# A change to a kernel

A Trainium2 kernel in raw Bass. Each change is traced through the code before it is run; then its result is given, and at the end why.

## The inputs

From the reference program:

~~~python
kernel_name = 'mk_adaln_d1_jaxref_r4_15fa87'
_drawn_inputs = setup_inputs
def setup_inputs(seed: int=0):
    np.random.seed(seed)
    _w = jnp.asarray
    def _L0_attn_setup():
        import jax, jax.numpy as jnp
        import numpy as np
        import math
        B, L, D, H = (32, 128, 1024, 32)
        HD = D // H
        key = jax.random.key(seed)
        ks = jax.random.split(key, 9)
        s = 1.0 / math.sqrt(D)
        return {'x': jax.random.normal(ks[0], (B, L, D), jnp.float32), 'Wq': jax.random.normal(ks[1], (D, D), jnp.float32) * s, 'bq': jax.random.normal(ks[2], (D,), jnp.float32) * s, 'Wk': jax.random.normal(ks[3], (D, D), jnp.float32) * s, 'bk': jax.random.normal(ks[4], (D,), jnp.float32) * s, 'Wv': jax.random.normal(ks[5], (D, D), jnp.float32) * s, 'bv': jax.random.normal(ks[6], (D,), jnp.float32) * s, 'Wo': jax.random.normal(ks[7], (D, D), jnp.float32) * s, 'bo': jax.random.normal(ks[8], (D,), jnp.float32) * s}
    _L0_attn_in = _L0_attn_setup()
    def _L0_ffn_setup():
        import jax, jax.numpy as jnp
        import numpy as np
        LORA_SCALE = 16.0 / jnp.sqrt(16.0)
        TOP_K = 2
        key = jax.random.key(seed)
        k1, k2, k3, k4 = jax.random.split(key, 4)
        B_, S, D, O, E, R = (4, 512, 1024, 1024, 4, 16)
        x = jax.random.normal(k1, (B_, S, D), dtype=jnp.float32)
        router_w = jax.random.normal(k2, (E, D), dtype=jnp.float32) * 0.02
        A = jax.random.normal(k3, (E, R, D), dtype=jnp.float32) * 0.02
        B = jax.random.normal(k4, (O,), dtype=jnp.float32)
        B = jax.random.normal(k4, (E, O, R), dtype=jnp.float32) * 0.02
        return {'x': x, 'router_w': router_w, 'A': A, 'B': B}
    _L0_ffn_in = _L0_ffn_setup()
    _L0_c = _w((lambda *s: np.random.randn(*s).astype(np.float32) * 0.05)(4, 1024))
    _L0_wmod = _w((lambda *s: np.random.randn(*s).astype(np.float32) * 0.05)(1024, 6 * 1024) * 1024 ** (-0.5))
    _d = {'L0_attn_x': _L0_attn_in['x'], 'L0_attn_Wq': _L0_attn_in['Wq'], 'L0_attn_bq': _L0_attn_in['bq'], 'L0_attn_Wk': _L0_attn_in['Wk'], 'L0_attn_bk': _L0_attn_in['bk'], 'L0_attn_Wv': _L0_attn_in['Wv'], 'L0_attn_bv': _L0_attn_in['bv'], 'L0_attn_Wo': _L0_attn_in['Wo'], 'L0_attn_bo': _L0_attn_in['bo'], 'L0_ffn_router_w': _L0_ffn_in['router_w'], 'L0_ffn_A': _L0_ffn_in['A'], 'L0_ffn_B': _L0_ffn_in['B'], 'L0_c': _L0_c, 'L0_wmod': _L0_wmod}
    _x0 = _d['L0_attn_x']
    _d['L0_attn_x'] = jax.random.normal(jax.random.fold_in(jax.random.key(seed), 1), (4, 1024, 1024), dtype=_x0.dtype)
    del _x0
    return _d
def setup_inputs(seed=0):
    import zlib
    import numpy as np
    out = dict(_drawn_inputs(seed))
    spreads = {}
    factors = {'L0_attn_bq': 61.738, 'L0_attn_bk': 64.0, 'L0_attn_bv': 6.779, 'L0_attn_bo': 7.477}
    for name, (base, spread) in spreads.items():
        noise = np.random.default_rng([zlib.crc32(name.encode()), seed]).standard_normal(out[name].shape)
        drawn = base * np.exp(spread * noise) if base else spread * noise
        out[name] = jnp.asarray(drawn.astype(out[name].dtype))
    for name, factor in factors.items():
        out[name] = (out[name] * factor).astype(out[name].dtype)
    return out
~~~

## The kernel

This version passes the check below. Parts that the changes do not touch are left out, as marked.

~~~python
from contextlib import ExitStack
import numpy as np
import concourse.bass as bass
from concourse import mybir
F32 = mybir.dt.float32
F32R = mybir.dt.float32r
BF16 = mybir.dt.bfloat16
ALU = mybir.AluOpType
ACT = mybir.ActivationFunctionType
AX = mybir.AxisListType
P = 128
BANK = 512
# ... lines 13 to 15 left out
MASKED = -3.0e38
def wait_apart(eng, sem, value, tally):
    eng.wait_ge(sem, value)
    eng.sem_inc(tally, 1)
class Chain:
    def __init__(self, eng, sem, tally, base=0):
        self.eng, self.sem, self.tally, self.value = eng, sem, tally, base
    def link(self, ins):
        ins.then_inc(self.sem, 1)
        self.value = self.value + 1
        wait_apart(self.eng, self.sem, self.value, self.tally)
def adaln_block(nc, x, Wq, bq, Wk, bk, Wv, bv, Wo, bo, router_w, lora_a, lora_b, c, wmod, out):
    NB, L, D = x.shape
    KT = D // P
    TT = L // P
    HD = D // HEADS
    HG = P // HD
# ... lines 33 to 38 left out
    QK_ROWS = 3 * HD
    SHIFT_ROW = QK_ROWS
# ... lines 41 to 45 left out
    v_tok = nc.dram_tensor("v_tok", [NG, P, TT, P], F32).ap()
# ... lines 47 to 49 left out
    with ExitStack() as top:
        def keep(name, shape, dt=F32):
            return top.enter_context(nc.sbuf_tensor(name, shape, dt))
        ident = keep("ident", [P, P])
# ... lines 54 to 58 left out
        tally = top.enter_context(nc.semaphore("tally"))
        with ExitStack() as early:
            xn = early.enter_context(nc.sbuf_tensor("xn", [P, TT, D], F32))
            x_loaded = [early.enter_context(nc.semaphore(f"x_loaded{i}")) for i in range(QC)]
            def load_x(sp, b):
                half = TT // QC
# ... lines 65 to 70 left out
def prepare(nc, s):
    tally = s["tally"]
    (NB, D, KT, NR, ER, E, R, ident, bias_col, mod1_col, silu_c, down_t, up_t, mod_rows) = (
        s[n] for n in "NB D KT NR ER E R ident bias_col mod1_col silu_c down_t up_t mod_rows".split())
# ... lines 75 to 77 left out
    with ExitStack() as ctx:
        def sb(name, shape, dt=F32):
            return ctx.enter_context(nc.sbuf_tensor(name, shape, dt))
        def sem(name):
            return ctx.enter_context(nc.semaphore(name))
# ... lines 83 to 121 left out
        def _(pool):
            nc.gpsimd.memset(ident[:], 0.0).then_inc(ident_ready, 1)
            pool.wait_ge(ident_ready, 1)
            nc.gpsimd.affine_select(out=ident[:], in_=ident[:], compare_op=ALU.not_equal, fill=1.0, base=0,
                                    pattern=[[-1, P]], channel_multiplier=1).then_inc(ident_ready, 1)
        @block.tensor
        def _(pe):
            pe.wait_ge(ident_ready, 2)
            pe.wait_ge(small_loaded, 16 * (6 + E))
            nc.tensor.transpose(ps_small[:, 0:CB], c_in[:], ident[0:CB, 0:CB])
            nc.tensor.transpose(ps_small[:, P:P + 3 * KT], bias_in[:], ident[0:3 * KT, 0:3 * KT]).then_inc(small_done, 1)
            pe.wait_ge(silu_ready, 1)
            for k in range(KT):
                pe.wait_ge(small_copied, k + 1)
                nc.tensor.transpose(ps_small[:, 0:NR], down_in[:, k * P:(k + 1) * P], ident[0:NR, 0:NR])
                nc.tensor.transpose(ps_small[0:ER, P:2 * P], up_in[:, k], ident[:]).then_inc(small_done, 1)
# ... lines 138 to 145 left out
            nc.tensor.transpose(ps_small[:, 0:MR], mod1_in[:], ident[0:MR, 0:MR]).then_inc(small_done, 1)
# ... lines 147 to 157 left out
        def _(dve):
            chain = Chain(dve, dve_chain, tally)
# ... lines 160 to 171 left out
            for j in range(MC):
                part = slice(32 * j, 32 * j + NB)
                nc.vector.tensor_copy(rows[part], ps_mod[part]).then_inc(rows_ready, 1)
# ... lines 175 to 179 left out
def project(nc, s):
    tally = s["tally"]
    (xn, x_loaded, load_x, NB, L, D, KT, TT, QC, NG, ident, bias_col, mod1_col, silu_c, mod_rows, w_cols, qk_split, v_tok) = (
        s[n] for n in "xn x_loaded load_x NB L D KT TT QC NG ident bias_col mod1_col silu_c mod_rows w_cols qk_split v_tok".split())
# ... lines 184 to 186 left out
    with ExitStack() as ctx:
        def sb(name, shape, dt=F32):
            return ctx.enter_context(nc.sbuf_tensor(name, shape, dt))
        def sem(name):
            return ctx.enter_context(nc.semaphore(name))
        first_stats = sb("first_stats", [P, TT, 2, 6])
        first_mv = sb("first_mv", [P, TT, 2])
        first_rstd = sb("first_rstd", [P, TT])
# ... lines 195 to 197 left out
        minus_half = sb("minus_half", [P, TT])
# ... lines 199 to 208 left out
        v_out = sb("v_out", [P, TT, P])
# ... lines 210 to 245 left out
        def groups(eng, body, *cuts):
            for part, (lo, hi) in enumerate(zip((0,) + cuts, cuts + (KT,))):
                if hi - lo == 1:
                    body(lo, part)
                else:
                    with eng.Fori(lo, hi) as g:
                        body(g, part)
        @block.sync
        def _(sp):
            def keep(n, m):
                wait_apart(sp, w_copied, 3 * n + m + 1, tally)
# ... lines 257 to 263 left out
            def batch(b, first=False, last=False):
                if not last:
                    wait_apart(sp, h_turned, NH * (b + 1), tally)
# ... lines 267 to 269 left out
                def group(g, part):
                    n = b * KT + g
                    def refill(m):
                        if first and part < 2:
                            keep(n + 1, m)
                        if first and part == 0:
                            wait_apart(sp, w_turned, 3 * (n + 1) + m + 1, tally)
                            load_natural(sp, m, g + 2)
                        else:
                            if first and part == 1:
                                sp.wait_ge(w_kept[m], 16 * KT)
                            if last and part > 0:
                                return
                            wait_apart(sp, w_lo_done, 3 * (n + 1) + m + 1, tally)
                            load_weights(sp, m, (g + 2) % KT)
                    wait_apart(sp, v_copied, QC * (n + 2), tally)
# ... lines 286 to 295 left out
                    if last and part < 2:
                        wait_apart(sp, mod_done, g + 1, tally)
# ... lines 298 to 312 left out
        def _(pool):
# ... lines 314 to 318 left out
            def batch(b, first=False, last=False):
                for i in range(NH):
                    half, k = divmod(i, KT)
                    pool.wait_ge(h_hi_done, NH * b + i + 1)
                    cols = slice(half * BANK, (half + 1) * BANK)
                    nc.gpsimd.tensor_tensor(h_lo[:, k, cols], h_full[:, i % 3], h_hi[:, k, cols].bitcast(F32), ALU.subtract).then_inc(h_lo_done, 1)
                def group(g, part):
                    if not (last and part == 1):
                        for m in range(3):
                            weights_lo(b * KT + g + 1, m)
                    if not last:
                        rsqrt((b + 1) * TT + g)
# ... lines 331 to 334 left out
            half = TT // QC
# ... lines 336 to 343 left out
        def _(act):
# ... lines 345 to 347 left out
            def split_hi(n, g, u):
# ... lines 349 to 351 left out
                wait_apart(act, unit_done, UNITS * n + u + 1, tally)
                bias = bias_col[:, bass.ds(ORDER[m] * KT + g, 1)]
                nc.scalar.activation(qk_hi[:, m - 1, ch * BANK:(ch + 1) * BANK], ps_u[u % 2][:], ACT.Identity, bias=bias, scale=1.0).then_inc(hi_done, 1)
            def copy_v(n, ch):
# ... lines 356 to 358 left out
                half = TT // QC
# ... lines 360 to 375 left out
            def batch(b, first=False, last=False):
# ... lines 377 to 380 left out
                def group(g, part):
                    n = b * KT + g
                    copied = first and part == 0
                    more = not (last and part == 1)
# ... lines 385 to 399 left out
        def _(dve):
# ... lines 401 to 403 left out
            def layernorm(tile, t):
                chain = Chain(dve, dve_chain, tally, (tile - TT) * 3)
# ... lines 406 to 413 left out
            def batch(b, first=False, last=False):
                cols = mod1_col[:].rearrange("p (b v k) -> p b v k", b=NB, v=2)
                for i in range(NH):
# ... lines 417 to 419 left out
                    nc.vector.tensor_scalar(h_full[:, i % 3], ps_h[i % 2][:], cols[:, b, 1, k:k + 1], cols[:, b, 0, k:k + 1],
                                            ALU.mult, ALU.add).then_inc(h_full_done, 1)
                with dve.Fori(0, KT) as g:
                    n = b * KT + g
                    for u in range(UNITS):
                        if last and u == UNITS - 1:
                            wait_apart(dve, mod_done, g + 1, tally)
                            for j in range(SEG):
                                part = slice(32 * j, 32 * j + NB)
                                nc.vector.tensor_copy(rows[part, bass.ds(g, 1)], ps_w[part, 0:1]).then_inc(rows_ready, 1)
                        m, ch = divmod(u, QC)
                        bias = bias_col[:, bass.ds(ORDER[m] * KT + g, 1)]
                        if m == 0:
                            dve.wait_ge(unit_done, UNITS * n + u + 1)
                            dve.wait_ge(v_copied, QC * n + ch + 1)
                            nc.vector.tensor_scalar(v_feat[:, ch], ps_u[u % 2][:], bias, None, ALU.add).then_inc(unit_free, 1)
                        else:
                            dve.wait_ge(hi_done, (UNITS - QC) * n + u - QC + 1)
                            part = slice(ch * BANK, (ch + 1) * BANK)
                            nc.vector.scalar_tensor_tensor(qk_lo[:, m - 1, part], ps_u[u % 2][:], bias, qk_hi[:, m - 1, part].bitcast(F32),
                                                           ALU.add, ALU.subtract).then_inc(unit_free, 1)
                    if not last:
                        for i in range(QC):
                            dve.wait_ge(x_loaded[i], 16 * (b + 2))
                        layernorm((b + 1) * TT + g, g)
            half = TT // QC
# ... lines 446 to 462 left out
        def _(pe):
            def turn_w(n, m):
# ... lines 465 to 467 left out
                for k in range(KT):
                    last = nc.tensor.transpose(ps_w[:, k], w_nat[:, m, k * P:(k + 1) * P], ident[:])
# ... lines 470 to 472 left out
            def batch(b, first=False, last=False):
                for i in range(NH):
                    half, k = divmod(i, KT)
                    if k == 0:
                        pe.wait_ge(xn_ready, TT * b + (half + 1) * (TT // QC))
                    pe.wait_ge(h_full_done, NH * b + i + 1)
                    for t in range(BANK // P):
                        done = nc.tensor.transpose(ps_h[i % 2][:, t * P:(t + 1) * P], xn[:, half * (BANK // P) + t, k * P:(k + 1) * P], ident[:])
                    done.then_inc(h_turned, 1)
                def group(g, part):
                    n = b * KT + g
                    turn = first and part == 0
                    def unit(u):
                        m, ch = divmod(u, QC)
                        if ch == 0:
                            pe.wait_ge(w_lo_done, 3 * n + m + 1)
                        if m == 0:
                            wait_apart(pe, h_lo_done, NH * b + KT * (ch + 1) + 3, tally)
                        pe.wait_ge(unit_free, UNITS * n + u + 1)
                        tok = slice(ch * BANK, (ch + 1) * BANK)
                        for k in range(KT):
                            for j, (w, h) in enumerate(((w_hi, h_hi), (w_lo, h_hi), (w_hi, h_lo))):
                                last = nc.tensor.matmul(ps_u[u % 2][:], w[:, m, k], h[:, k, tok], start=k == 0 and j == 0, stop=k == KT - 1 and j == 2)
                        last.then_inc(unit_done, 1)
                    def turn_v(ch):
                        pe.wait_ge(unit_free, UNITS * n + ch + 1 + 2)
                        pe.wait_ge(v_copied, QC * n + ch + 1)
                        for t in range(BANK // P):
                            last = nc.tensor.transpose(ps_v[ch][:, t * P:(t + 1) * P], v_feat[:, ch, t * P:(t + 1) * P], ident[:])
                        last.then_inc(v_turned, 1)
                    unit(0)
                    unit(1)
                    unit(2)
                    turn_v(0)
                    turn_v(1)
                    if turn:
                        turn_w(n + 1, 0)
                    if last:
                        pe.wait_ge(wm_loaded, 16 * (g + 1))
                        wait_apart(pe, rows_ready, SEG * g + SEG, tally)
                        for k in range(KT):
                            for j in range(SEG):
                                done = nc.tensor.matmul(ps_w[32 * j:32 * j + NB, 0], silu_c[:, k], wm[:, k, j * P:(j + 1) * P],
                                                        start=k == 0, stop=k == KT - 1)
                        done.then_inc(mod_done, 1)
                    unit(3)
                    unit(4)
                    if turn:
                        turn_w(n + 1, 1)
                    unit(5)
                    if turn:
                        turn_w(n + 1, 2)
                groups(pe, group, *((KT - 1,) if first else ()))
            pe.sem_inc(rows_ready, SEG)
            batches(pe, batch)
def attend(nc, s):
    tally = s["tally"]
    (L, KT, TT, HD, HG, QC, NG, SCALE, QK_ROWS, SHIFT_ROW, ident, qk_split, v_tok, att_raw, att_sum) = (
        s[n] for n in "L KT TT HD HG QC NG SCALE QK_ROWS SHIFT_ROW ident qk_split v_tok att_raw att_sum".split())
    SLOTS = 4
    CT = BANK // P
    steps = [(ch, j) for ch in reversed(range(QC)) for j in range((ch + 1) * CT)]
    NSTEP = len(steps)
    diagonal = [k for k, (ch, j) in enumerate(steps) if j >= ch * CT]
    full = [k for k, (ch, j) in enumerate(steps) if j < ch * CT]
    ADDS = HG * (len(full) - 1)
    PBUF = 4
    rows = [(i, ch, h) for i in range(TT) for ch in range(i // CT + 1) for h in range(HG)]
    NROW = len(rows)
    ROW_USES = NROW + 1
    HALF = NROW // 2
    ends = [k for k, (ch, j) in enumerate(steps) if j == (ch + 1) * CT - 1]
    assert QC == 2 and full == list(range(PBUF))
    assert NROW == 4 * NSTEP and NG % SLOTS == 0 and NSTEP % PBUF == 0
    def strewn(i, last):
        one = [(1, u) for u in range(HALF, NROW)] if not (last and i + 1 >= SLOTS) else []
        two = [(2, u) for u in range(HALF)] if not (last and i + 2 >= SLOTS) else []
        return one + two[:3] + [(1, NROW)] + two[3:] if one else []
    def order(t, p):
        return ROW_USES * (t + 1) + HALF + p
    with ExitStack() as ctx:
        def sb(name, shape, dt=F32):
            return ctx.enter_context(nc.sbuf_tensor(name, shape, dt))
        def sem(name):
            return ctx.enter_context(nc.semaphore(name))
        q_st = [sb(f"q_st{i}", [SHIFT_ROW + 1, HG, L], F32R) for i in range(SLOTS)]
        k_st = [sb(f"k_st{i}", [SHIFT_ROW + 1, HG, L], F32R) for i in range(SLOTS)]
        v_sb = [sb(f"v_sb{i}", [P, TT, P]) for i in range(SLOTS)]
# ... lines 561 to 568 stand in the diff
        att = sb("att", [P, QC, BANK])
        sums = sb("sums", [P, QC, BANK])
        ps_s = [ctx.enter_context(nc.psum_tensor(f"ps_s{i}", [P, 2, BANK], F32)) for i in range(2)]
        ps_r = [ctx.enter_context(nc.psum_tensor(f"ps_r{i}", [P, BANK], F32)) for i in range(2)]
        first_banks = ps_r + [ps[:, j] for ps in ps_s for j in range(2)]
        FB = len(first_banks)
        ps_o = ctx.enter_context(nc.psum_tensor("ps_o", [P, BANK], F32))
        ps_sum = ctx.enter_context(nc.psum_tensor("ps_sum", [P, BANK], F32))
        const_ready, mask_ready, pool_const = sem("const_ready"), sem("mask_ready"), sem("pool_const")
        qkv_loaded = [sem(f"qkv_loaded{i}") for i in range(SLOTS)]
        slot_free = sem("slot_free")
        row_done, row_free, max_ready, dve_chain = sem("row_done"), sem("row_free"), sem("max_ready"), sem("dve_chain3")
        shift_loaded = [sem(f"shift_loaded{i}") for i in range(SLOTS)]
        score_done, score_free, masked = sem("score_done"), sem("score_free"), sem("masked")
        prob_free, out_free, add_done = sem("prob_free"), sem("out_free"), sem("add_done")
        att_stored = [sem(f"att_stored{i}") for i in range(QC)]
        block = ctx.enter_context(nc.Block())
        def groups(eng, body):
            with eng.Fori(0, NG // SLOTS - 1) as tb:
                for i in range(SLOTS):
                    body(tb, i, False)
            for i in range(SLOTS):
                body(NG // SLOTS - 1, i, True)
        @block.sync
        def _(sp):
            def load(t, slot):
                for place, part in ((0, 0), (1, 1), (2, 0)):
                    sp.dma_start(q_st[slot][place * HD:(place + 1) * HD].bitcast(F32), qk_split[t, part].rearrange("(h d) n -> d h n", d=HD)).then_inc(qkv_loaded[slot], 16)
                for place, part in ((0, 2), (1, 2), (2, 3)):
                    sp.dma_start(k_st[slot][place * HD:(place + 1) * HD].bitcast(F32), qk_split[t, part].rearrange("(h d) n -> d h n", d=HD)).then_inc(qkv_loaded[slot], 16)
                sp.dma_start(v_sb[slot][:], v_tok[t]).then_inc(qkv_loaded[slot], 16)
            def load_shift(slot, before):
                sp.wait_ge(row_free, before + 1 + 2)
                sp.dma_start(q_st[slot][SHIFT_ROW:SHIFT_ROW + 1].bitcast(F32).rearrange("o h n -> o (h n)"),
                             shift[:].bitcast(F32)).then_inc(shift_loaded[slot], 16)
            for t in range(SLOTS - 1):
                load(t, t)
            load_shift(0, NROW)
            def group(tb, i, last):
                t = tb * SLOTS + i
                if not (last and i > 0):
                    sp.wait_ge(slot_free, t + 1)
                    load(t + SLOTS - 1, (i + SLOTS - 1) % SLOTS)
                if not (last and i == SLOTS - 1):
                    load_shift((i + 1) % SLOTS, order(t, strewn(i, last).index((1, NROW))))
                b, g = (tb * SLOTS + i) // KT, (tb * SLOTS + i) % KT
                for n, k in enumerate(ends):
                    ch = steps[k][0]
                    cols = slice(ch * BANK, (ch + 1) * BANK)
                    wait_apart(sp, out_free, 2 * (QC * t + n + 1) + 2, tally)
                    sp.dma_start(att_raw[b, g, :, cols], att[:, ch]).then_inc(att_stored[ch], 16)
                    sp.dma_start(att_sum[b, g, :, cols], sums[::HD, ch]).then_inc(att_stored[ch], 16)
            groups(sp, group)
            for ch in range(QC):
# ... lines 623 to 635 stand in the diff
            pool.wait_ge(const_ready, SLOTS + 1)
            def group(tb, i, last):
                t = tb * SLOTS + i
                def add(k, h, heads):
                    if h == 0:
                        wait_apart(pool, score_free, 2 * NSTEP * t + 2 * (k + 1) + 2, tally)
                    if k > 1:
                        pool.wait_ge(add_done, ADDS * t + HG * (k - 2) + h + heads)
                    part = slice(h, h + heads)
                    so_far = prob[:, 0, part] if k == 1 else added[:, part]
                    nc.gpsimd.tensor_tensor(added[:, part], so_far, prob[:, k % PBUF, part], ALU.add).then_inc(add_done, heads)
                def mask(k):
                    ch, j = steps[k]
                    wait_apart(pool, score_free, 2 * NSTEP * t + 2 * (k + 1) + 2, tally)
                    off = j * P - ch * BANK
                    block_p = prob[:, k % PBUF, :, off:off + P]
                    nc.gpsimd.affine_select(out=block_p, in_=block_p, compare_op=ALU.is_ge, fill=0.0, base=0,
                                            pattern=[[0, HG], [1, P]], channel_multiplier=-1).then_inc(masked, 1)
                for k in full[1:-1]:
                    add(k, 0, HG)
                cuts = iter(((0, 2), (2, 1), (3, 1)))
                for k in diagonal:
                    mask(k)
                    for h, heads in [next(cuts)] if k in diagonal[:3] else []:
                        add(full[-1], h, heads)
            groups(pool, group)
        @block.scalar
        def _(act):
            act.sem_inc(score_free, 2)
            act.sem_inc(out_free, 2)
            for ch in range(QC):
                act.sem_inc(att_stored[ch], 32)
            def copy_out(t, n):
                k = ends[n]
                ch = steps[k][0]
                act.wait_ge(att_stored[ch], 32 * (t + 1))
                act.wait_ge(prob_free, NSTEP * t + k + 1 + PBUF)
                nc.scalar.activation(att[:, ch], ps_o[:], ACT.Copy).then_inc(out_free, 1)
                nc.scalar.activation(sums[:, ch], ps_sum[:], ACT.Copy).then_inc(out_free, 1)
            def group(tb, i, last):
                t = tb * SLOTS + i
                for k, (ch, j) in enumerate(steps):
                    off = max(j * P - ch * BANK, 0)
                    act.wait_ge(prob_free, NSTEP * t + k + 1)
                    if k - PBUF in full:
                        act.wait_ge(add_done, ADDS * t + HG * max(k - PBUF, 1))
                    for pair in range(2):
                        act.wait_ge(score_done, 2 * NSTEP * t + 2 * k + pair + 1)
                        nc.scalar.activation(prob[:, k % PBUF, 2 * pair:2 * pair + 2, off:], ps_s[pair][:, :, off:], ACT.Exp, scale=SCALE).then_inc(score_free, 1)
                    if k - 1 in ends:
                        copy_out(t, ends.index(k - 1))
                copy_out(t, QC - 1)
            groups(act, group)
        @block.vector
        def _(dve):
# ... lines 691 to 701 stand in the diff
                dve.wait_ge(max_ready, n + 1)
            def max_shift(before, bank):
                dve.wait_ge(row_done, before + 1)
                nc.vector.tensor_scalar(shift[:], bank[0:HG * TT, 0:P], -1.0, None, ALU.mult).then_inc(row_free, 1)
            for u in range(NROW):
                max_row(u, u, first_banks[u % FB])
            max_all(0, NROW)
            max_shift(NROW, first_banks[NROW % FB])
            for u in range(HALF):
                max_row(u, ROW_USES + u, first_banks[(ROW_USES + u) % FB])
            def group(tb, i, last):
                t = tb * SLOTS + i
                for p, (ahead, u) in enumerate(strewn(i, last)):
                    bank = ps_r[order(i, p) % 2]
                    if u == NROW:
                        dve.wait_ge(shift_loaded[i], 16 * (tb + 1))
                        max_shift(order(t, p), bank)
                    else:
                        max_row(u, order(t, p), bank)
                    if (ahead, u) == (1, NROW - 1):
                        max_all(t + 1, order(t, p + 1))
            groups(dve, group)
        @block.tensor
# ... lines 725 to 743 stand in the diff
                nc.tensor.transpose(bank[0:HG * TT, 0:P], row_max[:], ident[:]).then_inc(row_done, 1)
            def scores(t, slot, k, pair):
                ch, j = steps[k]
                off = max(j * P - ch * BANK, 0)
                off = min(off, BANK - 2 * P)
                pe.wait_ge(score_free, 2 * NSTEP * t + 2 * k + pair + 1)
                for h in range(2):
                    last = nc.tensor.matmul(ps_s[pair][:, h, off:], k_st[slot][:, 2 * pair + h, j * P:(j + 1) * P],
                                            q_st[slot][:, 2 * pair + h, ch * BANK + off:(ch + 1) * BANK], start=True, stop=True)
                last.then_inc(score_done, 1)
            def weigh(t, slot, k):
                ch, j = steps[k]
                off = max(j * P - ch * BANK, 0)
                if j == 0:
                    pe.wait_ge(out_free, 2 * (QC * t + ends.index(k + (ch + 1) * CT - 1)) + 2)
                if k in diagonal:
                    pe.wait_ge(masked, len(diagonal) * t + diagonal.index(k) + 1)
                else:
                    pe.wait_ge(score_free, 2 * NSTEP * t + 2 * (k + 1) + 2)
                for h in range(HG):
                    part = slice(h * HD, (h + 1) * HD)
                    last = nc.tensor.matmul(ps_o[part, off:], v_sb[slot][:, j, part], prob[:, k % PBUF, h, off:], start=j == 0, stop=k in ends)
                if k in full:
                    last.then_inc(prob_free, 1)
            def add_up(t, k):
                if k in full:
                    return
                ch, j = steps[k]
                off = max(j * P - ch * BANK, 0)
                if k in ends and ch > 0:
                    pe.wait_ge(add_done, ADDS * (t + 1))
                    for h in range(HG):
                        nc.tensor.matmul(ps_sum[h * HD:(h + 1) * HD, :], ones[:], added[:, h], start=False, stop=False)
                for h in range(HG):
                    last = nc.tensor.matmul(ps_sum[h * HD:(h + 1) * HD, off:], ones[:], prob[:, k % PBUF, h, off:], start=j == ch * CT, stop=k in ends)
                last.then_inc(prob_free, 1)
            pe.wait_ge(qkv_loaded[0], 16 * 7)
            for u in range(NROW):
                row(0, u, u, first_banks[u % FB], FB)
            turn_max(0, NROW, first_banks[NROW % FB], FB)
            pe.wait_ge(qkv_loaded[1], 16 * 7)
            for u in range(HALF):
                row(1, u, ROW_USES + u, first_banks[(ROW_USES + u) % FB], FB)
            pe.wait_ge(const_ready, SLOTS + 1)
            pe.wait_ge(row_free, ROW_USES + HALF + 2)
            def group(tb, i, last):
                t = tb * SLOTS + i
                todo = list(enumerate(strewn(i, last)))
                def pass_1():
                    if todo:
                        p, (ahead, u) = todo.pop(0)
                        bank = ps_r[order(i, p) % 2]
                        if u == NROW:
                            turn_max(t + 1, order(t, p), bank)
                        else:
                            slot = (i + ahead) % SLOTS
                            if ahead == 2 and u == 0:
                                pe.wait_ge(qkv_loaded[slot], 16 * 7 * (tb + 1 + (i + 2) // SLOTS))
                            row(slot, u, order(t, p), bank)
                pe.wait_ge(shift_loaded[i], 16 * (tb + 1))
                for k in range(NSTEP):
                    scores(t, i, k, 0)
                    pass_1()
                    if k > 0:
                        weigh(t, i, k - 1)
                    pass_1()
                    scores(t, i, k, 1)
                    pass_1()
                    if k > 0:
                        add_up(t, k - 1)
                    pass_1()
                while todo:
                    pass_1()
                weigh(t, i, NSTEP - 1)
                add_up(t, NSTEP - 1)
                pe.wait_ge(prob_free, NSTEP * (t + 1) + PBUF)
                pe.sem_inc(slot_free, 1)
            groups(pe, group)
def finish(nc, s):
    tally = s["tally"]
    (x, out, bo, NB, L, D, KT, E, R, ER, NR, ident, down_t, up_t, mod_rows, gate_rows, Wo, att_raw, att_sum, att_inv, HD, HG) = (
        s[n] for n in "x out bo NB L D KT E R ER NR ident down_t up_t mod_rows gate_rows Wo att_raw att_sum att_inv HD HG".split())
    T = 2
    CW = T * P
    CPB = L // CW
# ... lines 829 to 834 left out
    with ExitStack() as ctx:
        def sb(name, shape, dt=F32):
            return ctx.enter_context(nc.sbuf_tensor(name, shape, dt))
        def sem(name):
            return ctx.enter_context(nc.semaphore(name))
# ... lines 840 to 910 left out
        def _(sp):
            def load_raw(b, i):
                cols = slice((i % CPB) * CW, (i % CPB + 1) * CW)
                sp.dma_start(at_raw[:], att_raw[b + i // CPB].rearrange("g p n -> p g n")[:, :, cols]).then_inc(at_loaded, 16)
            def load_inv(b, i):
                cols = slice((i % CPB) * CW, (i % CPB + 1) * CW)
                for h in range(HG):
                    src = att_inv[b + i // CPB, :, h, cols].unsqueeze(0).to_broadcast([HD, KT, CW])
# ... lines 919 to 967 left out
            def chunk(b, i, last):
                n = b * CPB + i
                if not (last and i + 3 >= CPB):
                    wait_apart(sp, at_lo_done, n + 3, tally)
                    load_at(b, i + 3)
                wait_apart(sp, out_ready, T * (n + 1), tally)
# ... lines 974 to 976 left out
                if i == CPB - 1 and not last:
                    wait_apart(sp, gates_loaded, 16 * (b + 2), tally)
# ... lines 979 to 983 left out
        def _(pool):
# ... lines 985 to 987 left out
            nc.gpsimd.affine_select(out=lower[:], in_=lower[:], compare_op=ALU.is_gt, fill=0.0, base=0,
# ... lines 989 to 999 left out
            def chunk(b, i, last):
# ... lines 1001 to 1003 left out
                for a in range(T):
# ... lines 1005 to 1007 left out
                    nc.gpsimd.tensor_tensor(delta[:, a], delta[:, a], res[i % 2][:, a], ALU.add).then_inc(out_ready, 1)
            chunks(pool, chunk)
        @block.scalar
        def _(act):
            act.sem_inc(h2_ready, KP)
            cols = mod2_col[:].rearrange("p (b v k) -> p b v k", b=NB, v=2)
# ... lines 1014 to 1025 left out
            def chunk(b, i, last):
                n = b * CPB + i
                for q in range(TG):
                    if q == 0:
                        act.wait_ge(down_done, n + 1)
                    wait_apart(act, turned, TG * n + q + 1, tally)
                    for j in range(KP):
                        k = q * KP + j
                        nc.scalar.activation(h2t[:, k], ps_t[q % TB][:, j * CW:(j + 1) * CW], ACT.Identity,
                                             bias=cols[:, b, 0, k:k + 1], scale=cols[:, b, 1, k:k + 1]).then_inc(h2_ready, 1)
# ... lines 1036 to 1041 left out
        def _(dve):
# ... lines 1043 to 1050 left out
            def residual(b, i, u, chain):
# ... lines 1052 to 1054 left out
                cols = slice(hv * BANK, (hv + 1) * BANK)
# ... lines 1056 to 1059 left out
                nc.vector.tensor_tensor(y, ps_y[u % 2], bo_bc[:, cols], ALU.add).then_inc(y_free, 1)
                wait_apart(dve, y_free, UN * n + u + 1 + 2, tally)
                chain.link(nc.vector.tensor_tensor(y, y, gates_bc[:, 0, bb % 2, cols], ALU.mult))
                if u == 0:
                    dve.wait_ge(res_loaded[i % 2], 16 * (b * (CPB // 2) + i // 2 + 1))
                nc.vector.tensor_tensor(res[i % 2][:, a, cols], res[i % 2][:, a, cols], y, ALU.add).then_inc(x1_ready, 1)
# ... lines 1066 to 1075 left out
            def gates(n, chain):
# ... lines 1077 to 1081 left out
                chain.link(nc.vector.reduce_max(top1[:], lg, AX.X))
# ... lines 1083 to 1086 left out
                chain.link(nc.vector.tensor_tensor(above[:], above[:], equal[:], ALU.add))
                chain.link(nc.vector.reduce_sum(rank[:], above[:], AX.X))
                dve.wait_ge(exp_ready, n + 1)
                chain.link(nc.vector.scalar_tensor_tensor(kept[:], rank[:], 2.0, expo[:], ALU.is_lt, ALU.mult))
                chain.link(nc.vector.reduce_sum(denom[:], kept[:], AX.X))
# ... lines 1092 to 1095 left out
            def experts(b, i, units):
                n = b * CPB + i
                for u in units:
                    a, hv = divmod(u, HV)
                    cols = slice(hv * BANK, (hv + 1) * BANK)
# ... lines 1101 to 1103 left out
                    wait_apart(dve, d_done, UN * n + u + 1, tally)
                    nc.vector.tensor_tensor(delta[:, a, cols], ps_d[u % 2], gates_bc[:, 1, b % 2, cols], ALU.mult).then_inc(d_free, 1)
            def modulation():
                start = Chain(dve, start_chain, tally)
                dve.wait_ge(gate_loaded, 16 * 2 * NB)
                start.link(nc.vector.tensor_scalar(sign[:], gate_in[:], 0.0, 2.0, ALU.is_ge, ALU.mult))
# ... lines 1110 to 1112 left out
                nc.vector.scalar_tensor_tensor(gate_in[:], sign[:], -1.0, mag[:], ALU.add, ALU.mult).then_inc(gate_ready, 1)
# ... lines 1114 to 1133 left out
            chain = Chain(dve, dve_chain, tally)
# ... lines 1135 to 1140 left out
            def chunk(b, i, last):
                n = b * CPB + i
                ahead = not (last and i == CPB - 1)
                chain = Chain(dve, dve_chain, tally, n * (PRO + GATES) + PRO)
# ... lines 1145 to 1163 left out
        def _(pe):
            pe.sem_inc(down_done, 1)
            def project(b, i, u):
# ... lines 1167 to 1171 left out
                tok, cols = slice(a * P, (a + 1) * P), slice(hv * BANK, (hv + 1) * BANK)
                for g in range(KT):
                    for j, (h, w) in enumerate(((at_hi, wo_hi), (at_lo, wo_hi), (at_hi, wo_lo))):
                        last = nc.tensor.matmul(ps_y[u % 2], h[i % 2][:, g, tok], w[:, g, cols], start=g == 0 and j == 0, stop=g == KT - 1 and j == 2)
                last.then_inc(y_done, 1)
            def turn(n):
                pe.wait_ge(xn_ready, T * (n + 1))
                for q in range(TG):
                    if q % TB == 0:
                        pe.wait_ge(h2_ready, KT * n + (q // TB + 1) * KP)
                    for j in range(KP):
                        for a in range(T):
                            k = q * KP + j
                            last = nc.tensor.transpose(ps_t[q % TB][:, j * CW + a * P:j * CW + (a + 1) * P], xn[:, a, k * P:(k + 1) * P], ident[:])
# ... lines 1186 to 1193 left out
            def turn_mid(n):
                wait_apart(pe, mid_ready, n + 1, tally)
                for a in range(T):
                    last = nc.tensor.transpose(ps_l[0:ER, CW + a * P:CW + (a + 1) * P], mid[:, a], ident[:])
# ... lines 1198 to 1204 left out
            for t in range(KT):
                pe.wait_ge(wo_loaded[t], 16)
                pe.wait_ge(wo_lo_done, t + 1)
                for k in range(KT):
                    last = nc.tensor.transpose(ps_wo[t % 2][:, k], wo_in[t][:, k * P:(k + 1) * P], ident[:])
# ... lines 1210 to 1213 left out
            nc.tensor.transpose(ps_l[:, 0:2 * KT * NB], mod2_in[:], ident[0:2 * KT * NB, 0:2 * KT * NB]).then_inc(mod_turned, 1)
# ... lines 1215 to 1239 left out
~~~

## The check

Each version is built for the chip and then run in the instruction-level simulator with its race detector on. The run must end, and the outputs must be finite and agree with the reference within bounds. A version can fail by a data race, a semaphore race, a deadlock, NaN or inf, wrong values, a read of memory that it has not written, or a refusal by the build. The simulator fills memory that was never written with NaN and refuses most reads of bytes that still belong to an earlier tile.

## Change 1, to the kernel above

~~~diff
--- before.py
+++ after.py
@@ -561,8 +561,7 @@
         prob = sb("prob", [P, PBUF, HG, BANK])
         added = sb("added", [P, HG, BANK])
         ones = sb("ones", [P, HD])
-        ident_b = sb("ident_b", [P, P], BF16)
-        mask_b = sb("mask_b", [P, P], BF16)
+        row_mask = sb("row_mask", [P, BANK])
         part_max = sb("part_max", [P, HG * TT, QC])
         row_max = sb("row_max", [P, HG * TT])
         shift = sb("shift", [HG * TT, P], F32R)
@@ -623,13 +622,13 @@
                 sp.wait_ge(att_stored[ch], 32 * (NG + 1))
         @block.gpsimd
         def _(pool):
-            nc.gpsimd.memset(mask_b[:], 0.0).then_inc(pool_const, 1)
-            nc.gpsimd.tensor_copy(ident_b[:], ident[:]).then_inc(mask_ready, 1)
+            nc.gpsimd.memset(row_mask[:], 0.0).then_inc(pool_const, 1)
             pool.wait_ge(pool_const, 1)
-            nc.gpsimd.affine_select(out=mask_b[:], in_=mask_b[:], compare_op=ALU.is_ge, fill=MASKED, base=0,
+            last_block = row_mask[:, BANK - P:BANK]
+            nc.gpsimd.affine_select(out=last_block, in_=last_block, compare_op=ALU.is_ge, fill=MASKED, base=0,
                                     pattern=[[-1, P]], channel_multiplier=1).then_inc(mask_ready, 1)
             nc.gpsimd.memset(ones[:], 1.0).then_inc(const_ready, 1)
-            pool.wait_ge(mask_ready, 2)
+            pool.wait_ge(mask_ready, 1)
             pool.wait_ge(const_ready, 1)
             for i in range(SLOTS):
                 nc.gpsimd.memset(k_st[i][SHIFT_ROW:SHIFT_ROW + 1].bitcast(F32), 1.0).then_inc(const_ready, 1)
@@ -691,11 +690,18 @@
             dve.sem_inc(row_free, 2)
             nc.vector.memset(part_max[:], MASKED).then_inc(dve_chain, 1)
             dve.wait_ge(dve_chain, 1)
+            dve.wait_ge(mask_ready, 1)
             def max_row(u, before, bank):
                 i, ch, h = rows[u]
                 width = min(BANK, (i + 1) * P - ch * BANK)
-                dve.wait_ge(row_done, before + 1)
-                nc.vector.reduce_max(part_max[:, h * TT + i, ch:ch + 1], bank[:, 0:width], AX.X).then_inc(row_free, 1)
+                part = part_max[:, h * TT + i, ch:ch + 1]
+                if ch == i // CT:
+                    wait_apart(dve, row_done, before + 1, tally)
+                    nc.vector.tensor_tensor_reduce(bank[:, 0:width], bank[:, 0:width], row_mask[:, BANK - width:BANK], 1.0, MASKED,
+                                                   ALU.add, ALU.max, part).then_inc(row_free, 1)
+                else:
+                    dve.wait_ge(row_done, before + 1)
+                    nc.vector.reduce_max(part, bank[:, 0:width], AX.X).then_inc(row_free, 1)
             def max_all(n, before):
                 dve.wait_ge(row_free, before + 2)
                 nc.vector.reduce_max(row_max[:], part_max[:], AX.X).then_inc(max_ready, 1)
@@ -725,19 +731,14 @@
         def _(pe):
             pe.sem_inc(prob_free, PBUF)
             pe.sem_inc(slot_free, 1)
-            pe.wait_ge(mask_ready, 2)
             def row(slot, u, before, bank, banks=2):
                 i, ch, h = rows[u]
                 width = min(BANK, (i + 1) * P - ch * BANK)
                 cols = max(width, 2 * P)
-                on_diagonal = ch == i // CT
                 if not (isinstance(before, int) and before < banks):
                     pe.wait_ge(row_free, before - banks + 1 + 2)
-                last = nc.tensor.matmul(bank[:, 0:cols], q_st[slot][0:QK_ROWS, h, i * P:(i + 1) * P],
-                                        k_st[slot][0:QK_ROWS, h, ch * BANK:ch * BANK + cols], start=True, stop=not on_diagonal)
-                if on_diagonal:
-                    last = nc.tensor.matmul(bank[:, width - P:width], ident_b[:], mask_b[:], start=False, stop=True)
-                last.then_inc(row_done, 1)
+                nc.tensor.matmul(bank[:, 0:cols], q_st[slot][0:QK_ROWS, h, i * P:(i + 1) * P],
+                                 k_st[slot][0:QK_ROWS, h, ch * BANK:ch * BANK + cols], start=True, stop=True).then_inc(row_done, 1)
             def turn_max(t, before, bank, banks=2):
                 pe.wait_ge(max_ready, t + 1)
                 pe.wait_ge(row_free, before - banks + 1 + 2)
~~~

### Trace

1. The hunks in order:
 - SBUF: `ident_b` and `mask_b` (BF16, [P, P]) go; `row_mask` (F32, [P, 512]) arrives.
 - Pool: memset of all of `row_mask`, then `affine_select` on its last 128 columns. `mask_ready` now counts 1 instead of 2, and `ident` is no longer copied.
 - DVE: a wait on `mask_ready` 1. `max_row` on diagonal chunks becomes a `tensor_tensor_reduce` in place in the PSUM bank, with its result in `part_max`. Its wait goes through `wait_apart`, which raises `tally`.
 - PE: the wait on `mask_ready` and the second (mask) matmul go. `row` is now a single matmul with `start=True, stop=True`, and `row_done` still rises by 1.

2. Space. The growth is 2048 - 512 = 1536 bytes per partition. The total after the change:
 - `q_st` and `k_st`: 8 x 16384 = 131072.
 - `v_sb`: 16384, giving 147456.
 - `prob`: 32768, giving 180224.
 - `added`: 8192, giving 188416.
 - `ones` 128 and `row_mask` 2048, giving 190592.
 - `part_max` 256, `row_max` 128, `shift` 512, giving 191488.
 - `att` and `sums`: 8192, giving 199680.
 
 The Trainium skill's SBUF page puts usable space near 208 KiB, so about 13,100 bytes remain for tensors kept across phases. `ident` takes 512. The others are on left-out lines. From their names and the input sizes, `down_t` is about 8 x 68 x 4 = 2176 and `up_t` about 4096, and `bias_col`, `mod1_col` and `silu_c` together about 480. That gives roughly 206944, with about 6 KB spare. The kept part is an estimate because its shapes are not printed.

3. Mask contents. `pattern=[[-1, P]], channel_multiplier=1` with base 0 gives p - j. `is_ge` keeps 0 where j <= p and fills -3.0e38 where j > p. Row p is a query and column j a key, so this is the causal mask. Columns 0..383 remain 0 from the memset. The select reads what the memset wrote, and `pool.wait_ge(pool_const, 1)` stands between them, so the cross-core warning for Pool does not bite.

4. Is the mask aligned with the scores for every width?
 - i=0: ch=0, width=128, slice `row_mask[:, 384:512]`, the triangle alone.
 - i=2: width 384, slice 128:512, giving 256 zeros and then the triangle on bank columns 256..383, which are keys 256..383 for queries 256..383. Correct.
 - i=3: width 512, the whole mask.
 - i=4, ch=1: (5)*128 - 512 = 128, the triangle again.
 - i=7, ch=1: 512, the whole mask.
 - i=4..7 with ch=0: 0 != 1, so the `else` branch runs a plain maximum over 512 earlier keys.
 
 The old mask matmul wrote `width - P:width` under the same test, so the masked set matches.

5. Are the unread columns of `cols` a problem? At i=0 the matmul writes 256 columns and DVE reads 128. The other 128 are written and unread. DVE reads no unwritten column, since width <= cols always.

6. Arithmetic. A score plus -3.0e38 stays above -3.4e38, so nothing reaches inf. Scale is 1.0, the start value is MASKED and the reduction is `ALU.max`. Each row has its diagonal key unmasked, so the result is the true row maximum. Adding 0 leaves a score unchanged. Entries of `part_max` that no row writes (i < 4, ch=1) keep the memset value, as `max_all` needs.

7. Operand legality. `bank` is the only PSUM tensor input and `row_mask` is in SBUF, which meets the rule of at most one PSUM input for VectorE on the Trainium skill's PSUM page. The output is fp32 into PSUM, a 4-byte dtype. `part` is [P, 1] fp32 in SBUF. There is one SBUF tensor input, so the two-quadrant hang cannot arise. The arguments read as out, in0, in1, scale, start value, op0, op1, accumulator. The builder's signature is not printed, but the eight values match that reading in type and order. Both kinds of bank, `ps_r[i]` and `ps[:, j]`, accept `[:, 0:width]`.

8. Who orders DVE's new write into the bank?
 - Against the matmul before it: `wait_apart(dve, row_done, before + 1, tally)`. PE alone raises `row_done`, once per use. For u=0 it waits for 1; for u=47 it waits for 48; `turn_max` is use 48 and `max_shift` waits for 49. These counts are unchanged by dropping the second matmul, as only the last one incremented.
 - Against the next matmul: PE waits `row_free` at `before - banks + 1 + 2`. With FB = 6, use 6 waits for 3, which is the seed of 2 plus use 0's increment. That increment sits on the `tensor_tensor_reduce` itself, so it covers both the bank write and the read.
 - In the steady loop with 2 banks, use n waits for n + 1, meaning uses 0..n-2 are free. The bank that use n refills is released.

9. Could the old data or bits left by DVE's write disturb PE? DVE does not alter the written-bits, and the next matmul has `start=True`, which overwrites. `turn_max` is a transpose that overwrites `bank[0:32, 0:128]`, and `max_shift` reads exactly that area. No accumulation crosses.

10. Do `ps_s` banks used at the start stay safe for `scores`? PE waits `row_free` at ROW_USES + HALF + 2 = 49 + 24 + 2 = 75 before the groups, which is all 73 opening uses plus the seed. DVE's writes into them have then finished.

11. `part_max` on one queue. The memset is followed by `dve.wait_ge(dve_chain, 1)`. `max_all(0, 48)` waits `row_free` 50, which is all 48 results plus 2, so every accumulator output has landed. After it, `dve.wait_ge(max_ready, n + 1)` separates its read from the next tensor's writes. Consecutive `max_row` calls write different columns, and each in-place read and write of a bank covers the same elements in the same order.

12. Mask readiness. DVE's first read of `row_mask` comes after `dve.wait_ge(mask_ready, 1)`. The only increment is on the `affine_select`, itself issued after the memset completed, so all 512 columns are covered. PE no longer reads any Pool mask, so its dropped wait protects nothing; its other Pool-written operands, `ones` and the shift row of `k_st`, still have `pe.wait_ge(const_ready, SLOTS + 1)`. The rows `0:QK_ROWS` come under `qkv_loaded`.

13. Leftover counts and deadlock. No printed wait asks for `mask_ready` 2 any longer: Pool asks for 1, after its own increment. Pool reaches that increment without waiting on DVE or PE, so no cycle forms. `tally` gains 32 diagonal rows x 32 groups = 1024 increments and no printed line waits on it. The Trainium skill does not say what ceiling a semaphore has.

14. Weighing. The riskiest new access is DVE's in-place write of a PSUM bank that PE refills. It is closed by `.then_inc(row_free, 1)` on that instruction and PE's `row_free` wait. What stays open is small: the unprinted signature of the new builder call and the estimated kept tensors in SBUF. Masks, counts and ordering all close, so the forecast is a pass.

Verdict before the run: it passes the check (chance of passing: 86 in 100).

### Result

The version passed the check. It also gave the right result on a Trainium2 chip.

## Why change 1 passed

A near version failed with a data race:

~~~text
RaceCondition: Single-core race (core 0)
WRITE(junk) without proper synchronization with prior op WRITE(junk) which is DVE instruction #470, but this WRITE is only synchronized with DVE instructions through #469.
Prior Instruction I-4968 : DVE TENSOR_TENSOR_REDUCE_ADD_MAX out=[dt.float32@junk_set:[[512, 128], [1, 128]], dt.float32@part_max_set:[[64, 128], [1, 1]]] in=[dt.float32@ps_r0_set:[[512, 128], [1, 128]], dt.float32@row_mask_set+384:[[512, 128], [1, 128]], -300000000000000000000000000000000000000, 1] isa_opcode=174 verify=True op_name=TENSOR_TENSOR_REDUCE_ADD_MAX rd1_en=True subdim=0 shape=CustomDveShape.TTSS imm2=0.0 row=1 perf_max=0 stateful=False 
[cut]
~~~

From that version to this one:

~~~diff
--- before.py
+++ after.py
@@ -563,5 +563,4 @@
         ones = sb("ones", [P, HD])
         row_mask = sb("row_mask", [P, BANK])
-        junk = sb("junk", [P, BANK])
         part_max = sb("part_max", [P, HG * TT, QC])
         row_max = sb("row_max", [P, HG * TT])
@@ -699,5 +698,5 @@
                 if ch == i // CT:
                     wait_apart(dve, row_done, before + 1, tally)
-                    nc.vector.tensor_tensor_reduce(junk[:, 0:width], bank[:, 0:width], row_mask[:, BANK - width:BANK], 1.0, MASKED,
+                    nc.vector.tensor_tensor_reduce(bank[:, 0:width], bank[:, 0:width], row_mask[:, BANK - width:BANK], 1.0, MASKED,
                                                    ALU.add, ALU.max, part).then_inc(row_free, 1)
                 else:
~~~

The easiest place to break is the elementwise output of `tensor_tensor_reduce`, which nobody reads but which must land somewhere. Here it goes back into `bank[:, 0:width]`. Reuse of a bank is ordered: the instruction carries `.then_inc(row_free, 1)`, PE waits `row_free` at `before - banks + 1 + 2` before refilling, and DVE waits `row_done` at `before + 1` before touching the bank again. With two banks, use n waits for n + 1, so the two seeds plus uses 0 to n-2 are complete, and use n-2 is the last user of that bank.

The near version sent the output to one shared `junk`. Consecutive diagonal rows then wrote the same bytes, while the PE wait reaches only as far back as the bank rotation. The message says the later write was synchronized with DVE through #469, not #470. The printed prior operation reads `ps_r0` over 128 columns and writes the first column of `part_max`, so it is row 0, likely its first use. The second operation is cut; likely it is row 1, whose opening matmul waits on no `row_free` because `before < banks`. The deciding rule comes from the message and the code's waits: two DVE writes to the same bytes need a completion wait or an explicit drain between them. The Trainium skill agrees that the DRAIN after every DVE op is no data-visibility fence.

The trace in hindsight. The forecast was right. Step 8 decided it by tying the in-place write to `row_free` and `row_done`; step 11 added that the accumulator columns differ.

Step 12 is false where it says "its other Pool-written operands, `ones` and the shift row of `k_st`": PE also reads Pool-written `ident`, `added` and the masked parts of `prob`. The last two are guarded by `add_done` and `masked`; `ident` was awaited by PE through `ident_ready` in `prepare`.

Step 2 rested on guessed shapes for the kept tensors, and step 7 on an unprinted builder signature. The pass settles both, as well as the `tally` doubt in step 13.

To carry over. When a VectorE reduction also produces an elementwise output that nobody reads, check what orders two successive writes of that output. A buffer that rotates under existing semaphores can be safe where one shared scratch tile is not.
